# A change to a kernel

A Trainium2 kernel in raw Bass. Each change is traced through the code before it is run; then its result is given, and at the end why.

## The inputs

From the reference program:

~~~python
kernel_name = 'mk_gnn_resnorm_d4_gnn_r32_c1c59d'
~~~

The reference program's inputs, by name, type and shape:

~~~text
x: float32 [3125, 64]
src: int32 [53125]
dst: int32 [53125]
edge_weight: float32 [53125]
edge_weight1: float32 [53125, 1]
node_vec1: float32 [3125, 1]
L0_gnn_W1: float32 [64, 64]
L0_gnn_b1: float32 [64]
L0_gnn_W2: float32 [64, 64]
L0_gnn_b2: float32 [64]
L1_gnn_eW1: float32 [129, 128]
L1_gnn_eb1: float32 [128]
L1_gnn_eW2: float32 [128, 128]
L1_gnn_eb2: float32 [128]
L1_gnn_nW1: float32 [192, 128]
L1_gnn_nb1: float32 [128]
L1_gnn_nW2: float32 [128, 64]
L1_gnn_nb2: float32 [64]
L2_gnn_W1: float32 [64, 1]
L2_gnn_W2: float32 [64, 1]
L2_gnn_W3: float32 [64, 64]
L2_gnn_W4: float32 [64, 192]
L3_gnn_W: float32 [11, 64, 64]
L3_gnn_bias: float32 [64]
~~~

## The kernel

This version passes the check below. Parts that the changes do not touch are left out, as marked.

~~~python
import math
import numpy as np
import concourse.bass as bass
from concourse import mybir
from contextlib import ExitStack, contextmanager
F32, BF16, I32 = mybir.dt.float32, mybir.dt.bfloat16, mybir.dt.int32
ALU = mybir.AluOpType
ACT = mybir.ActivationFunctionType
X = mybir.AxisListType.X
P = 128
V, E, D, H = 3125, 53125, 64, 128
NB = 25
B = V // NB
CH = E // B
W = 18
WIN = P * W
CAP = P
NC = NB + 1
NT = NB * NC
MW = 3128
KMAX = 10
REC = 8
DUP = 4
# ... lines 24 to 32 left out
        self.eng, self.sem, self.base, self.n = eng, sem, 0, 0
# ... lines 34 to 49 left out
def place_edges(nc, a, c, t):
    with ExitStack() as s:
        sb = lambda n, sh, d: s.enter_context(nc.sbuf_tensor(n, sh, d))
        sem = lambda n: s.enter_context(nc.semaphore(n))
# ... lines 54 to 68 left out
        edges_in, pool_edges_in, weights_in, consts = map(sem, ("edges_in", "pool_edges_in", "weights_in", "consts"))
# ... lines 70 to 78 left out
            def _(sp):
                sp.dma_start(dst_i[:], a["dst"].rearrange("(p j) -> p j", p=B)).then_inc(dst_in, 16)
                sp.wait_ge(start_ready, 1)
                load_windows(sp, ew, a["edges"], 0, 9, edges_in)
                sp.wait_ge(edges_in, 16 * 18)
            @block.scalar
            def _(act):
                act.wait_ge(start_ready, 1)
                load_windows(act, ew, a["edges"], 9, 18, edges_in)
# ... lines 88 to 130 left out
            def _(pe):
                pe.wait_ge(counted, 2)
                pe.wait_ge(consts, 2)
                nc.tensor.matmul(ps_cnt[0:1, 0:NB], c.ones[0:B, 0:1], cnt[:], start=True, stop=True
                                 ).then_inc(start_sum, 1)
# ... lines 136 to 149 left out
        two = sb("two", [P, NB * W // 2, NC], BF16)
# ... lines 151 to 249 left out
            def _(pool):
                pool.wait_ge(cast, 2)
                for i in range(2):
                    nc.gpsimd.tensor_tensor(w_rest[i][:], ww[:, :, :, i], rec[:, :, :, 2 + 3 * i], ALU.subtract
                                            ).then_inc(cut, 1)
                pool.wait_ge(cast, 4)
                for i in range(2):
                    nc.gpsimd.tensor_tensor(rec[:, :, :, 4 + 3 * i], w_rest[i][:], rec[:, :, :, 3 + 3 * i],
                                            ALU.subtract)
            @block.sync
            def _(sp):
                load_windows(sp, ww, a["weights"], 0, HALF, weights_in)
                sp.wait_ge(weights_in, 16 * NB)
# ... lines 263 to 276 left out
        HOT = W // 2
# ... lines 278 to 280 left out
        rows = sb("rows", [P, 2, REC // DUP, W, NC * DUP], BF16)
# ... lines 282 to 285 left out
        with nc.Block() as block:
# ... lines 287 to 309 left out
            def _(pe):
                pe.sem_inc(win_used, 2)
                def body(b, k):
                    pe.wait_ge(dve_ready, b + 1)
                    pe.wait_ge(act_ready, b + 1)
                    pe.wait_ge(slot_used, b + 1)
                    for j in range(W):
                        last = nc.tensor.matmul(ps_slot[k][:, 0:NC * REC], ohr[:, k, j, :], rows[:, k, :, j, :],
                                                start=(j == 0), stop=(j == W - 1))
                    last.then_inc(win_used, 1)
                in_pairs(pe, NB, body)
            @block.scalar
            def _(act):
# ... lines 323 to 327 left out
                def body(b, k):
                    act.wait_ge(stage_set, b + 1)
                    act.wait_ge(act_ready, b)
                    for j in range(HOT, W):
                        last = nc.scalar.activation(away[:, j - HOT, :], c.iota1_bf[:], ACT.Abs,
                                                    bias=stage[:, k, j - HOT:j - HOT + 1], scale=-1.0)
# ... lines 334 to 341 left out
def edge_tables(nc, c, t, slots, rows_d):
    with ExitStack() as s:
        sb = lambda n, sh, d: s.enter_context(nc.sbuf_tensor(n, sh, d))
        sem = lambda n: s.enter_context(nc.semaphore(n))
# ... lines 346 to 357 left out
        with nc.Block() as block:
# ... lines 359 to 372 left out
            def _(pool):
                for f in (3, 4):
                    nc.gpsimd.tensor_copy(tab[:, f], field[f]).then_inc(pool_tabbed, 1)
                nc.gpsimd.memset(t.wparts[:, 6, :], 1.0)
# ... lines 377 to 390 left out
            def _(act):
                for f in range(3):
                    nc.scalar.copy(tab[:, f], field[f]).then_inc(tabbed, 1)
                for g in range(4):
                    n = min(8, NC - 8 * g)
                    act.wait_ge(rowed, g + 1)
                    nc.scalar.copy(row_sb[:, 8 * g:8 * g + n, :], ps[g][0:B, 0:n, :]).then_inc(row_out, 1)
            @block.sync
            def _(sp):
                blocks = rows_d.rearrange("(q c r) -> q c r", c=NC, r=P)
                main = rows_d.rearrange("(n u c r) -> u c n r", u=5, c=NC, r=P)
                sp.wait_ge(row_out, 4)
                for u in range(5):
                    sp.dma_start(main[u, 0:NB], row_sb[u * NB:(u + 1) * NB, 0:NB, :]).then_inc(rows_out, 16)
                sp.dma_start(blocks[:, NB, :], row_sb[:, NB, :]).then_inc(rows_out, 16)
                sp.wait_ge(rows_out, 16 * 6)
def l0_inputs(nc, ctx, t):
# ... lines 408 to 435 stand in the diff
                      (w.wd[:], a[n + "eW1"][2 * D].partition_broadcast(P)),
                      (w.eb2[:], a[n + "eb2"].partition_broadcast(P))):
        sp.dma_start(out_, in_).then_inc(w.w_in, 16)
def count_matrices(nc, a, c, t, m2_d, l0):
    with ExitStack() as s:
        sb = lambda n, sh, d: s.enter_context(nc.sbuf_tensor(n, sh, d))
        sem = lambda n: s.enter_context(nc.semaphore(n))
# ... lines 443 to 450 left out
        stored = [sem("panel0_stored"), sem("panel1_stored")]
        padded, staged, hot_ready, counted, moved, added, wdone = map(sem, (
            "padded", "codes_staged", "onehots_ready", "counted", "blocks_moved", "extras_added", "w_summed"))
# ... lines 454 to 456 left out
        with nc.Block() as block:
            @block.gpsimd
            def _(pool):
                nc.gpsimd.memset(t.mat[0:B, :, V:MW], 0.0)
# ... lines 461 to 466 stand in the diff
                dve.sem_inc(added, 1)
# ... lines 468 to 535 left out
            def _(act):
                act.wait_ge(padded, 1)
                def body(b, k):
                    for g, tiles in enumerate(GROUPS):
# ... lines 540 to 543 left out
                        nc.scalar.copy(panel[k][:, tiles[0] * B:(tiles[0] + n) * B], A2[bank][0:B, 0:n * B])
                        nc.scalar.copy(t.mat[0:B, tiles[0]:tiles[0] + n, bass.ds(b * B, B)],
                                       A1[bank][0:B, 0:n * B].rearrange("p (c n) -> p c n", n=B)).then_inc(moved, 1)
# ... lines 547 to 554 stand in the diff
                for g in range(2):
                    load_xT(sp, a, l0, g)
# ... lines 557 to 581 left out
def normalize(nc, dve, S, y, stats, mv, std, rstd, out, var_ready, std_ready, counted=0, known=0, chunks=1,
              chunk_done=None):
# ... lines 584 to 601 left out
def roots(nc, act, c, mv, std, var_ready, std_ready):
    act.wait_ge(var_ready, 1)
    nc.scalar.activation(std[:], mv[:, :, 1], ACT.Sqrt, bias=c.eps[0:B, :]).then_inc(std_ready, 1)
# ... lines 605 to 607 left out
def gcn_layers(nc, a, c, t, l0, l1):
    with ExitStack() as s:
        sb = lambda n, sh, d: s.enter_context(nc.sbuf_tensor(f"L0_{n}", sh, d))
        sem = lambda n: s.enter_context(nc.semaphore(f"L0_{n}"))
        pb = lambda n: s.enter_context(nc.psum_tensor(f"L0_{n}", [P, 512], F32))
        parts = [sb(f"gparts{i}", [B, NB, 3, D], BF16) for i in range(2)]
        xT, W1, W2, b1, b2, groups = l0.xT, l0.W1, l0.W2, l0.b1, l0.b2, l0.groups
# ... lines 615 to 625 stand in the diff
            @block.sync
            def _(sp):
                for g in range(2, len(groups)):
# ... lines 629 to 636 stand in the diff
                    if g >= 2:
                        pe.wait_ge(parts_ready, g - 1)
                    for b in blocks:
                        last = nc.tensor.matmul(psZ[g % 2][0:B, (b % 6) * D:(b % 6 + 1) * D],
                                                xT[g % 2][:, b % 6 * B:(b % 6 + 1) * B],
                                                W1[:], start=True, stop=True)
                    last.then_inc(h_ready, 1)
                pe.wait_ge(parts_ready, len(groups))
                def turn(b):
                    pe.wait_ge(summed, b + 1)
                    if b >= 2:
                        pe.wait_ge(relued, b - 1)
                    nc.tensor.transpose(psT[b % 2][0:D, 0:B], sumr[b % 2][:], c.ident[0:B, 0:B]).then_inc(turned, 1)
                def times_w2(b):
                    pe.wait_ge(relued, b + 1)
                    if b >= 2:
                        pe.wait_ge(parts_ready, len(groups) + b - 1)
                    nc.tensor.matmul(psZ[b % 2][0:B, 0:D], hT[b % 2][:], W2[:], start=True, stop=True
                                     ).then_inc(z_ready, 1)
                for b in range(NB):
                    if b >= 2:
                        pe.wait_ge(summed, b - 1)
                    spread(pe, nc, t.mat, b, parts[0], psA[b % 2]).then_inc(sums, 1)
# ... lines 660 to 666 left out
                pe.wait_ge(parts_ready, len(groups) + NB)
                for b in range(NB):
                    if b >= 2:
                        pe.wait_ge(y2, b - 1)
                    spread(pe, nc, t.mat, b, parts[1], psA[b % 2]).then_inc(sums, 1)
            @block.scalar
            def _(act):
                act.wait_ge(small_in, 64)
                for b in range(NB):
# ... lines 676 to 682 stand in the diff
                S = Steps(dve, step)
                def hidden_parts(b):
                    dve.wait_ge(z_ready, b + 1)
                    dve.wait_ge(parts_ready, len(groups) + b)
                    split(nc, S, lambda r: parts[1][:, b, r, :], psZ[b % 2][0:B, 0:D], rest[:, 0, :]
                          ).then_inc(parts_ready, 1)
                dve.wait_ge(small_in, 64)
                dve.wait_ge(x_in, 16)
                nc.vector.tensor_tensor(t.xb[:], t.xb[:], b2[:].unsqueeze(1).broadcast_to([B, NB, D]), ALU.add
                                        ).then_inc(xb, 1)
                for g, blocks in enumerate(groups):
                    n, b = len(blocks), blocks[0]
                    src = psZ[g % 2][0:B, 0:n * D].rearrange("p (b d) -> p b d", d=D)
                    dve.wait_ge(h_ready, g + 1)
                    if g:
                        dve.wait_ge(parts_ready, g)
                    split(nc, S, lambda r: parts[0][:, b:b + n, r, :], src, rest[:, 0:n, :]).then_inc(parts_ready, 1)
# ... lines 700 to 710 left out
                for b in range(NB):
# ... lines 712 to 716 left out
                    else:
                        dve.wait_ge(y2, b)
                    S(nc.vector.reduce_sum(sumr[k][:], psA[k][0:B, 0:3 * D].rearrange("p (r d) -> p d r", r=3), X))
                    S.wait()
                    nc.vector.tensor_tensor(y[:, b, :], sumr[k][:], t.xb[:, b, :], ALU.add).then_inc(y2, 1)
# ... lines 722 to 725 left out
                dve.wait_ge(y2, NB)
                normalize(nc, dve, S, y, bn, mv, std, rstd, t.xb, var, root, NB - 1, NB - 2
                          ).then_inc(xb, 1)
def edge_network(nc, a, c, t, rows_d, m2_d, w, l2):
    HOT = NC * P
    with ExitStack() as s:
        sb = lambda n, sh, d: s.enter_context(nc.sbuf_tensor(f"L1_{n}", sh, d))
        sem = lambda n: s.enter_context(nc.semaphore(f"L1_{n}"))
        pb = lambda n: s.enter_context(nc.psum_tensor(f"L1_{n}", [P, 512], F32))
# ... lines 735 to 741 stand in the diff
        eWa, eWb, eW2, nWa, nWb, nW2 = w.eWa, w.eWb, w.eW2, w.nWa, w.nWb, w.nW2
        eb1, nb1, nb2, wd, eb2, w_in = w.eb1, w.nb1, w.nb2, w.wd, w.eb2, w.w_in
        wd3 = sb("wd3", [P, 3, H], BF16)
        o += 2 * HOT
# ... lines 746 to 752 stand in the diff
        o += 16 * H
        e2 = [sb(f"e2_{i}", [P, 4 * H], F32)[:] for i in range(2)]
        e2 += [room[:, o + i * 8 * H:o + (i + 1) * 8 * H].bitcast(F32) for i in range(2)]
# ... lines 756 to 758 left out
        aggs = [sb(f"aggs{i}", [H, B], F32) for i in range(2)]
        z1 = sb("z1", [H, B], F32)
# ... lines 761 to 768 stand in the diff
        def load_rows(sp, b, k):
            sp.dma_start(srow[k][:], of_block(0, b).partition_broadcast(P)).then_inc(src_in[k], 16)
            sp.dma_start(drow[k][0:SPAN, :], of_block(1, b).partition_broadcast(SPAN)).then_inc(rows_in[k], 16)
            sp.dma_start(drow[k][SPAN:B, :], of_block(1, b).partition_broadcast(B - SPAN)).then_inc(rows_in[k], 16)
            sp.dma_start(drow[k][B:P, :], rows[2:5, bass.ds(b, 1)].rearrange("f o n -> f (o n)")
# ... lines 774 to 780 left out
        with nc.Block() as block:
# ... lines 782 to 794 stand in the diff
                    if g >= 2:
                        pe.wait_ge(x1t_ready, g - 1)
                    for i, b in enumerate(blocks):
                        last = nc.tensor.transpose(ps_pre[g % 2][0:D, i * P:i * P + B], t.xb[:, b, :],
# ... lines 799 to 804 stand in the diff
                        pe.wait_ge(q_cut, g - 1)
                    for i, b in enumerate(blocks):
                        last = nc.tensor.matmul(ps_z2[g % 2][0:B, i * H:(i + 1) * H], x1T[:, b * B:(b + 1) * B],
                                                eWb[:], start=True, stop=True)
                    last.then_inc(q_ps, 1)
            @block.scalar
            def _(act):
# ... lines 812 to 818 stand in the diff
                    if g < len(tile_groups):
                        act.wait_ge(q_ps, g + 1)
                        nc.scalar.copy(q_part(g, 0), q_sum(g)).then_inc(q_cast, 1)
                    if g >= 1:
                        act.wait_ge(q_cut, g)
                        nc.scalar.copy(q_part(g - 1, 1), q_rest(g - 1)).then_inc(q_cast, 1)
            @block.vector
            def _(dve):
                S = Steps(dve, prep)
                dve.wait_ge(w_in, 16 * 11)
                split(nc, S, lambda r: wd3[:, r, :], wd[:], rest[:, 0:H]).then_inc(wd_set, 1)
                dve.wait_ge(turned, len(tile_groups))
                S(nc.vector.tensor_tensor(t.xb[:], t.xb[:], nb2[:].unsqueeze(1).broadcast_to([B, NB, D]), ALU.add))
                dve.wait_ge(wd_set, 1)
                for g in range(len(tile_groups) + 1):
                    if g < len(tile_groups):
                        dve.wait_ge(q_cast, max(1, 2 * g))
# ... lines 836 to 854 left out
        with nc.Block() as block:
# ... lines 856 to 875 left out
            def _(pe):
# ... lines 877 to 879 left out
                def layer1(b, k, g):
                    bank, tiles = (k * NG + g) % 2, GROUPS[g]
                    lo, hi = tiles[0] * P, (tiles[-1] + 1) * P
# ... lines 883 to 998 left out
            def _(dve):
# ... lines 1000 to 1083 left out
                S.n = 3 * (NB + 1)
                normalize(nc, dve, S, t.xa, bn, mv, std, rstd, t.xb, var, root, NB - 1)
# ... lines 1086 to 1099 stand in the diff
def message_layer(nc, a, c, t, m2_d, l2):
    with ExitStack() as s:
        sb = lambda n, sh, d: s.enter_context(nc.sbuf_tensor(f"L2_{n}", sh, d))
        sem = lambda n: s.enter_context(nc.semaphore(f"L2_{n}"))
# ... lines 1104 to 1111 stand in the diff
        sumr = [sb(f"sumr{i}", [B, D], F32) for i in range(2)]
        rest = sb("rest", [B, 4, D], F32)
        old = lambda lo, hi: t.src1[0:B, lo * NB:hi * NB].rearrange("p (b s) -> p b s", s=hi - lo)
        bn, mv = old(0, 6), old(6, 8)
# ... lines 1116 to 1124 stand in the diff
        cols = lambda g: slice(groups[g][0] * B, (groups[g][-1] + 1) * B)
        z_of = lambda g: psZ[g % 2][0:B, 0:len(groups[g]) * 2 * D].rearrange("p (b d) -> p b d", d=2 * D)
# ... lines 1127 to 1135 stand in the diff
                    nc.gpsimd.tensor_scalar(nv, nv, c.sign[D:D + 2, :], 0.0, ALU.mult, ALU.max).then_inc(nv_set, 1)
            @block.scalar
            def _(act):
                for b in range(HEAD, NB):
                    for to, of in spans(t.mat[:, b, :], m2_d[b]):
                        act.dma_start(to, of).then_inc(tail_in, 16)
                def keep_columns(g):
                    n = len(groups[g])
# ... lines 1144 to 1150 stand in the diff
                for g, blocks in enumerate(groups):
                    if g + 1 < len(groups):
                        keep_columns(g + 1)
                    act.wait_ge(hmu_ps, g + 1)
                    nc.scalar.activation(feat[0:D, cols(g)], psM[g % 2][0:D, 0:len(blocks) * B], ACT.Relu
                                         ).then_inc(hmut, 1)
                roots(nc, act, c, mv, std, var, root)
            @block.tensor
            def _(pe):
                def turn(g):
                    if g >= 2:
                        pe.wait_ge(x2t, g - 1)
                    for i, b in enumerate(groups[g]):
                        last = nc.tensor.transpose(psT[g % 2][0:D, i * P:i * P + B], t.xb[:, b, :], c.ident[0:B, 0:B])
                    last.then_inc(turned, 1)
                turn(0)
                pe.wait_ge(w_in, 16 * 7)
                pe.wait_ge(w_set, 1)
                nc.tensor.matmul(psG[0:D + 2, 128:128 + D], w1pm[:], W4a[:], start=True, stop=True)
                for i in range(2):
                    last = nc.tensor.matmul(psG[0:B, i * D:(i + 1) * D], w2pm[:, i, :], W4b[:], start=True,
                                            stop=True)
                last.then_inc(g_ps, 1)
                def hidden(g):
                    n = len(groups[g])
                    pe.wait_ge(x2t, g + 1)
                    if g >= 2:
                        pe.wait_ge(hmut, g - 1)
# ... lines 1179 to 1184 stand in the diff
                    k, n = g % 2, len(blocks)
                    if g + 2 < len(groups):
# ... lines 1187 to 1189 left out
                    if g >= 2:
                        pe.wait_ge(parts_ready, g - 1)
                    pe.wait_ge(nv_set, g + 1)
                    pe.wait_ge(hmut, g + 1)
# ... lines 1194 to 1197 left out
                    last.then_inc(z_ps, 1)
                pe.wait_ge(tail_in, 32 * (NB - HEAD))
                pe.wait_ge(parts_ready, len(groups))
# ... lines 1201 to 1205 left out
            def _(dve):
# ... lines 1207 to 1232 left out
                for b in range(NB):
# ... lines 1234 to 1244 left out
                    v.scalar_tensor_tensor(t.xa[:, b, :], r, 0.0, t.xb[:, b, :], ALU.max, ALU.add).then_inc(kept, 1)
                    if b >= 1:
                        S(v.bn_stats(bn[:, b - 1, :], t.xa[:, b - 1, :]))
# ... lines 1248 to 1250 left out
                normalize(nc, dve, S, t.xa, bn, mv, std, rstd, t.xb, var, root, NB - 1, NB - 2)
def polynomial_layer(nc, a, c, t, out):
    with ExitStack() as s:
        sb = lambda n, sh, d: s.enter_context(nc.sbuf_tensor(f"L3_{n}", sh, d))
# ... lines 1255 to 1264 stand in the diff
        bn, mv = old(0, 6), old(6, 8)
        std, rstd = t.src1[0:B, 8 * NB:9 * NB], t.src1[0:B, 9 * NB:10 * NB]
        scaled = t.src1[0:B, 10 * NB:10 * NB + 4 * D].rearrange("p (b d) -> p b d", d=D)
        x_last = t.src1[0:B, 10 * NB + 4 * D:10 * NB + 6 * D]
        psA = [pb(f"psA{i}") for i in range(2)]
        psX = [pb(f"psX{i}") for i in range(6)]
# ... lines 1271 to 1279 stand in the diff
        y = t.xa
        PER = 4
# ... lines 1282 to 1297 stand in the diff
                    n = len(blocks)
                    if g == 2:
# ... lines 1300 to 1306 stand in the diff
                    last = scale_weights(k)
                last.then_inc(wk_set, 1)
                def stage(first):
                    for i in range(2):
                        nc.scalar.copy(wk[:, i * D:(i + 1) * D],
                                       Wk[:, bass.ds(first + i, 1), :].rearrange("p o d -> p (o d)")
                                       ).then_inc(wk_staged, 1)
                act.wait_ge(wk_set, 2)
                stage(KMAX - 2)
                with act.Fori(0, KMAX - 2, 2) as it:
                    it = it.with_bounds(min_val=0, max_val=KMAX - 4)
                    act.wait_ge(sums, NB * it + NB + 1)
                    stage(KMAX - 4 - it)
                roots(nc, act, c, mv, std, var, root)
            @block.tensor
            def _(pe):
                def turn(g):
                    if g >= 2:
                        pe.wait_ge(x3t, g - 1)
# ... lines 1326 to 1331 stand in the diff
                pe.wait_ge(wk_set, 1)
                for g, blocks in enumerate(groups):
                    if g + 2 < len(groups):
                        turn(g + 2)
                    pe.wait_ge(x3t, g + 1)
                    if g >= 2:
                        pe.wait_ge(parts_ready, 4 * (g - 1))
                    for i, b in enumerate(blocks):
                        last = nc.tensor.matmul(psY[g % 2][0:B, i * D:(i + 1) * D], x3T[:, b * B:(b + 1) * B],
                                                Wk[:, KMAX, :], start=True, stop=True)
                    last.then_inc(y_ps, 1)
                pe.sem_inc(sums, 1)
                pe.wait_ge(parts_ready, NB)
                def products(it):
                    pe.wait_ge(wk_staged, it + 2)
                    pe.wait_ge(xw_used, NB * it + 1)
# ... lines 1348 to 1452 left out
def edge_sums(nc, name, g, table, pick, node, acc):
    C = D + 3
    with ExitStack() as s:
        sb = lambda n, sh, d: s.enter_context(nc.sbuf_tensor(f"{name}_{n}", sh, d))
        pick_i, node_f, rows = sb("pick_i", [B, 1], I32), sb("node_f", [B, 1], F32), sb("rows", [B, C], F32)
# ... lines 1458 to 1486 left out
            def _(pool):
                with pool.Fori(0, CH) as it:
                    pool.wait_ge(staged, it + 1)
                    nc.gpsimd.tensor_tensor(turn[:], g.ident[0:B, 0:1], g.ident[0:B, 0:1], ALU.add
                                            ).then_inc(turns, 1)
                    nc.gpsimd.indirect_dma_start(
                        out=rows[:, 0:D], out_offset=None, in_=table,
                        in_offset=bass.IndirectOffsetOnAxis(ap=pick_i[:, 0:1], axis=0)).then_inc(gathered, 16)
            @block.tensor
            def _(pe):
                with pe.Fori(0, CH) as it:
                    pe.wait_ge(gathered, 16 * it + 16)
                    pe.wait_ge(hot_ready, it + 1)
                    for k, blocks in enumerate(banks):
                        for i, b in enumerate(blocks):
                            last = nc.tensor.matmul(ps[0:B, k, i * C:(i + 1) * C], g.hot[:, b * B:(b + 1) * B],
                                                    rows[:], start=True, stop=True)
                    last.then_inc(product, 1)
def edge_network_sums(nc, g, p_table, q_table, wd, eb1, eb2, eW2, acc):
    with ExitStack() as s:
        sb = lambda n, sh, d: s.enter_context(nc.sbuf_tensor(f"EN_{n}", sh, d))
# ... lines 1508 to 1553 left out
            def _(pool):
                with pool.Fori(0, CH) as it:
                    pool.wait_ge(staged, it + 1)
                    nc.gpsimd.tensor_tensor(turn[:], g.ident[0:B, 0:1], g.ident[0:B, 0:1], ALU.add
                                            ).then_inc(turns, 1)
                    nc.gpsimd.indirect_dma_start(
                        out=pre[:], out_offset=None, in_=p_table,
                        in_offset=bass.IndirectOffsetOnAxis(ap=src_i[:, 0:1], axis=0)).then_inc(gathered, 16)
                    nc.gpsimd.indirect_dma_start(
                        out=q[:], out_offset=None, in_=q_table,
                        in_offset=bass.IndirectOffsetOnAxis(ap=dst_i[:, 0:1], axis=0)).then_inc(gathered, 16)
            @block.scalar
            def _(act):
                with act.Fori(0, CH) as it:
                    act.wait_ge(summed, 3 * it + 3)
                    nc.scalar.activation(h1[:], pre[:], ACT.Silu).then_inc(h1_ready, 1)
                    act.wait_ge(turned, it + 1)
                    nc.scalar.copy(h1T[:], ps_t[:, 0:B]).then_inc(h1t_ready, 1)
                    act.wait_ge(z2_ready, it + 1)
                    nc.scalar.activation(h2[:], z2[:], ACT.Silu).then_inc(h2_ready, 1)
# ... lines 1574 to 1590 left out
def node_product(nc, name, g, terms, out, bias):
    with ExitStack() as s:
# ... lines 1593 to 1599 left out
        staged, turned, rows_t, product, kept = s.enter_context(cleared_semaphores(
# ... lines 1601 to 1603 left out
            def _(dve):
                dve.sem_inc(kept, 1)
                with dve.Fori(0, NB) as b:
                    dve.wait_ge(kept, b + 1)
                    for (rows, w), st in zip(terms, staged_rows):
                        last = nc.vector.tensor_copy(
                            st[:], rows[:, bass.ds(b, 1), 0:w.shape[0]].rearrange("p o d -> p (o d)"))
                    last.then_inc(staged, 1)
                    dve.wait_ge(product, b + 1)
                    nc.vector.tensor_tensor(out[:, bass.ds(b, 1), :].rearrange("p o d -> p (o d)"), ps[0:B, 0:N],
                                            bias, ALU.add).then_inc(kept, 1)
# ... lines 1615 to 1628 left out
            def _(act):
                with act.Fori(0, NB) as b:
                    act.wait_ge(turned, b + 1)
                    for rt, pt in zip(rowsT, ps_t):
                        last = nc.scalar.copy(rt[:], pt[0:rt.shape[0], 0:B])
                    last.then_inc(rows_t, 1)
# ... lines 1635 to 1637 left out
        def _(sp):
            sp.dma_start(table.rearrange("(b p) d -> p b d", p=B), rows).then_inc(stored, 16)
            sp.wait_ge(stored, 16)
def add_and_normalize(nc, name, c, g, x, y):
    with ExitStack() as s:
        step, var, root = s.enter_context(cleared_semaphores(nc, name, "norm_step", "var_ready", "std_ready"))
        with nc.Block() as block:
            @block.vector
            def _(dve):
                S = Steps(dve, step)
                S(nc.vector.tensor_tensor(y[:], y[:], x[:], ALU.add))
                normalize(nc, dve, S, y, g.bn, g.mv, g.std, g.rstd, x, var, root).then_inc(root, 1)
            @block.scalar
            def _(act):
                roots(nc, act, c, g.mv, g.std, var, root)
def any_order(nc, a, c, x, y, out):
    with ExitStack() as s:
        sb = lambda n, sh, d: s.enter_context(nc.sbuf_tensor(f"any_{n}", sh, d))
# ... lines 1656 to 1691 left out
            def _(sp):
                sp.dma_start(edges[:], a["edges"].rearrange("(p j) -> p j", p=B)).then_inc(loaded, 16)
                sp.dma_start(w[:], a["weights"].rearrange("(p j) -> p j", p=B)).then_inc(loaded, 16)
                sp.dma_start(x[:], a["x"].rearrange("(b p) d -> p b d", p=B)).then_inc(loaded, 16)
                with nc.allow_non_contiguous_dma("one load of a column"):
                    sp.dma_start(nv[:], a["node_vec1"].rearrange("(b p) -> p b", p=B)).then_inc(loaded, 16)
                for k in tables:
                    sp.dma_start(tables[k][0][:], tables[k][1]).then_inc(loaded, 16)
            @block.gpsimd
            def _(pool):
                nc.gpsimd.iota(g.nodes[:], [[1, V]], base=0, channel_multiplier=0,
                               allow_small_or_imprecise_dtypes=True)
                nc.gpsimd.memset(nothing[:], 0.0)
                nc.gpsimd.memset(g.own[:, :, 2], 1.0)
# ... lines 1706 to 1720 left out
                    v.tensor_scalar(tb("Wk")[:, k, :], tb("Wk")[:, k, :], inv, None, ALU.mult)
# ... lines 1722 to 1726 left out
            def _(dve):
                nc.vector.tensor_scalar(y[:], y[:], 0.0, None, ALU.max)
# ... lines 1729 to 1740 left out
            def _(act):
                nc.scalar.activation(z_out[:], z[:], ACT.Silu)
# ... lines 1743 to 1749 left out
            def _(dve):
                S, v = Steps(dve, step), nc.vector
                S(v.tensor_scalar(hmu[:], hmu[:], 0.0, None, ALU.max))
                S(v.tensor_tensor(hx[:], nv[:].unsqueeze(2).broadcast_to([B, NB, D]), wide(tb("w1r")[:]), ALU.mult))
                S(v.tensor_scalar(w2pm[:, 0, :], tb("w2r")[:], 0.0, None, ALU.max))
                S(v.tensor_scalar(w2pm[:, 1, :], tb("w2r")[:], -1.0, 0.0, ALU.mult, ALU.max))
                S.wait()
                v.tensor_scalar(hx[:], hx[:], 0.0, None, ALU.max)
# ... lines 1758 to 1762 left out
            def _(dve):
                S, v = Steps(dve, step), nc.vector
                for i, to in enumerate((he, side)):
                    S(v.tensor_tensor(to, acc[:, :, D + i:D + i + 1].broadcast_to([B, NB, D]), wide(w2pm[:, i, :]),
                                      ALU.mult))
                S.wait()
                v.tensor_tensor(he, he, side, ALU.add)
# ... lines 1770 to 1791 left out
            def _(act):
                act.wait_ge(step, 1)
                nc.scalar.activation(root_deg[:], dinv[:], ACT.Sqrt).then_inc(droot, 1)
# ... lines 1795 to 1800 left out
                def _(dve):
                    nc.vector.tensor_tensor(hx[:], y[:], each, ALU.mult)
# ... lines 1803 to 1805 left out
            with cleared_semaphores(nc, f"any_term{k}", "step") as (step,), nc.Block() as block:
                @block.vector
                def _(dve):
                    S, v = Steps(dve, step), nc.vector
                    S(v.tensor_tensor(hx[:], acc[:, :, 0:D], each, ALU.mult))
                    S(v.tensor_tensor(hmu[:], hmu[:], y[:], ALU.subtract))
                    S.wait()
                    v.tensor_tensor(y[:], hx[:], hmu[:], ALU.add)
        with nc.Block() as block:
            @block.vector
            def _(dve):
                nc.vector.tensor_tensor(y[:], y[:], wide(tb("bias")[:]), ALU.add)
# ... lines 1818 to 1821 left out
def program(nc, a, out):
    with ExitStack() as ctx:
        sb = lambda n, sh, d: ctx.enter_context(nc.sbuf_tensor(n, sh, d))
# ... lines 1825 to 1835 left out
        t.xa, t.xb = sb("xa", [B, NB, D], F32), sb("xb", [B, NB, D], F32)
        with ExitStack() as right:
# ... lines 1838 to 1844 left out
            with nc.If(placed == E):
                with ExitStack() as fast:
                    t.mat = fast.enter_context(nc.sbuf_tensor("mat", [P, NB, MW], BF16))
                    with ExitStack() as early2:
                        l2 = l2_weights(nc, early2)
                        with ExitStack() as early:
                            l0 = l0_inputs(nc, early, t)
                            count_matrices(nc, a, c, t, m2_d, l0)
                            right.close()
                            l1 = l1_weights(nc, early)
# ... lines 1855 to 1883 left out
~~~

## The check

Each version is built for the chip and then run in the instruction-level simulator with its race detector on. The run must end, and the outputs must be finite and agree with the reference within bounds. A version can fail by a data race, a semaphore race, a deadlock, NaN or inf, wrong values, a read of memory that it has not written, or a refusal by the build. The simulator fills memory that was never written with NaN and refuses most reads of bytes that still belong to an earlier tile.

## Change 1, to the kernel above

~~~diff
--- before.py
+++ after.py
@@ -408,28 +408,28 @@
     sb = lambda n, sh, d: ctx.enter_context(nc.sbuf_tensor(f"L0_{n}", sh, d))
     sem = lambda n: ctx.enter_context(nc.semaphore(f"L0_{n}"))
     l = Bag()
-    l.W1, l.W2, l.b1, l.b2 = sb("W1", [D, D], F32), sb("W2", [D, D], F32), sb("b1", [D, 1], F32), sb("b2", [B, D], F32)
+    l.W1, l.W2, l.b1, l.b2 = sb("W1", [B, D], F32), sb("W2", [P, D], F32), sb("b1", [D, 1], F32), sb("b2", [B, D], F32)
     l.groups = [range(g, min(g + 6, NB)) for g in range(0, NB, 6)]
-    xa = t.xa[0:D].rearrange("p b d -> p (b d)")
+    xa = t.xa[:].rearrange("p b d -> p (b d)")
     l.xT = [xa[:, i * 6 * B:(i + 1) * 6 * B] for i in range(2)]
     l.small_in, l.x_in, l.xT_in = sem("small_in"), sem("x_in"), [sem("xT0_in"), sem("xT1_in")]
     return l
 def load_xT(sp, a, l, g):
     lo, hi = l.groups[g][0] * B, (l.groups[g][-1] + 1) * B
-    sp.dma_start(l.xT[g % 2][:, 0:hi - lo], a["xT"][:, lo:hi]).then_inc(l.xT_in[g % 2], 16)
+    sp.dma_start(l.xT[g % 2][0:D, 0:hi - lo], a["xT"][:, lo:hi]).then_inc(l.xT_in[g % 2], 16)
 def l1_weights(nc, ctx):
     sb = lambda n, sh, d: ctx.enter_context(nc.sbuf_tensor(f"L1_{n}", sh, d))
     w = Bag()
-    w.eWa, w.eWb, w.eW2 = sb("eWa", [D, H], F32), sb("eWb", [D, H], F32), sb("eW2", [H, H], F32)
-    w.nWa, w.nWb, w.nW2 = sb("nWa", [D, H], F32), sb("nWb", [H, H], F32), sb("nW2", [H, D], F32)
+    w.eWa, w.eWb, w.eW2 = sb("eWa", [P, H], F32), sb("eWb", [P, H], F32), sb("eW2", [H, H], F32)
+    w.nWa, w.nWb, w.nW2 = sb("nWa", [P, H], F32), sb("nWb", [H, H], F32), sb("nW2", [H, D], F32)
     w.eb1, w.nb1, w.nb2 = sb("eb1", [H, 1], F32), sb("nb1", [H, 1], F32), sb("nb2", [B, D], F32)
     w.wd, w.eb2 = sb("wd", [P, H], F32), sb("eb2", [P, H], F32)
     w.w_in = ctx.enter_context(nc.semaphore("L1_weights_in"))
     return w
 def load_l1_weights(sp, a, w):
     n = "L1_gnn_"
-    for out_, in_ in ((w.eWa[:], a[n + "eW1"][0:D]), (w.eWb[:], a[n + "eW1"][D:2 * D]), (w.eW2[:], a[n + "eW2"]),
-                      (w.nWa[:], a[n + "nW1"][0:D]), (w.nWb[:], a[n + "nW1"][D:D + H]), (w.nW2[:], a[n + "nW2"]),
+    for out_, in_ in ((w.eWa[0:D], a[n + "eW1"][0:D]), (w.eWb[0:D], a[n + "eW1"][D:2 * D]), (w.eW2[:], a[n + "eW2"]),
+                      (w.nWa[0:D], a[n + "nW1"][0:D]), (w.nWb[:], a[n + "nW1"][D:D + H]), (w.nW2[:], a[n + "nW2"]),
                       (w.eb1[:], a[n + "eb1"].rearrange("(d o) -> d o", o=1)),
                       (w.nb1[:], a[n + "nb1"].rearrange("(d o) -> d o", o=1)),
                       (w.nb2[:], a[n + "nb2"].partition_broadcast(B)),
@@ -461,6 +461,9 @@
                 for k in range(2):
                     nc.gpsimd.memset(panel[k][:, V:MW], 0.0)
                 nc.gpsimd.memset(t.wsum[:], 0.0).then_inc(padded, 1)
+                pool.wait_ge(padded, 1)
+                for rows in (l0.W1[D:B], l0.W2[D:P], l0.xT[0][D:B], l0.xT[1][D:B]):
+                    nc.gpsimd.memset(rows, 0.0)
             @block.vector
             def _(dve):
                 dve.wait_ge(padded, 1)
@@ -547,8 +550,8 @@
                 in_pairs(act, NB, body)
             @block.sync
             def _(sp):
-                sp.dma_start(l0.W1[:], a["L0_gnn_W1"]).then_inc(l0.small_in, 16)
-                sp.dma_start(l0.W2[:], a["L0_gnn_W2"]).then_inc(l0.small_in, 16)
+                sp.dma_start(l0.W1[0:D], a["L0_gnn_W1"]).then_inc(l0.small_in, 16)
+                sp.dma_start(l0.W2[0:D], a["L0_gnn_W2"]).then_inc(l0.small_in, 16)
                 sp.dma_start(l0.b1[:], a["L0_gnn_b1"].rearrange("(d o) -> d o", o=1)).then_inc(l0.small_in, 16)
                 sp.dma_start(l0.b2[:], a["L0_gnn_b2"].partition_broadcast(B)).then_inc(l0.small_in, 16)
                 sp.dma_start(t.xb[:], a["x"].rearrange("(b p) d -> p b d", p=B)).then_inc(l0.x_in, 16)
@@ -615,11 +618,11 @@
         small_in, x_in, xT_in = l0.small_in, l0.x_in, l0.xT_in
         rest = sb("rest", [B, 6, D], F32)
         sumr = [sb(f"sumr{i}", [B, D], F32) for i in range(2)]
-        hT = [sb(f"hT{i}", [D, B], F32) for i in range(2)]
+        hT = [sb(f"hT{i}", [P, B], F32) for i in range(2)]
         bn, mv, std, rstd = norm_buffers(sb)
         psA, psT, psZ = ([pb(f"{n}{i}") for i in range(2)] for n in ("psA", "psT", "psZ"))
-        h_ready, parts_ready, sums, summed, turned, relued, z_ready, step, xb, y2, var, root = map(
-            sem, ("h_ready", "parts_ready", "sums_ready", "sum_kept",
+        zeroed, h_ready, parts_ready, sums, summed, turned, relued, z_ready, step, xb, y2, var, root = map(
+            sem, ("zeroed", "h_ready", "parts_ready", "sums_ready", "sum_kept",
                   "turned", "hidden_ready", "z_ready", "gcn_step", "x_bias", "rows_done", "var_ready", "std_ready"))
         y = t.xa
         with nc.Block() as block:
@@ -629,8 +632,15 @@
                     sp.wait_ge(h_ready, g - 1)
                     load_xT(sp, a, l0, g)
                 load_l1_weights(sp, a, l1)
+            @block.gpsimd
+            def _(pool):
+                nc.gpsimd.memset(hT[0][D:P], 0.0).then_inc(zeroed, 1)
+                nc.gpsimd.memset(hT[1][D:P], 0.0).then_inc(zeroed, 1)
+                for w in (l1.eWa, l1.eWb, l1.nWa):
+                    nc.gpsimd.memset(w[D:P], 0.0)
             @block.tensor
             def _(pe):
+                pe.wait_ge(zeroed, 2)
                 pe.wait_ge(small_in, 64)
                 for g, blocks in enumerate(groups):
                     pe.wait_ge(xT_in[g % 2], 16 * (g // 2 + 1))
@@ -676,7 +686,7 @@
                     act.wait_ge(turned, b + 1)
                     if b >= 2:
                         act.wait_ge(z_ready, b - 1)
-                    nc.scalar.activation(hT[b % 2][:], psT[b % 2][0:D, 0:B], ACT.Relu, bias=b1[:]).then_inc(relued, 1)
+                    nc.scalar.activation(hT[b % 2][0:D], psT[b % 2][0:D, 0:B], ACT.Relu, bias=b1[:]).then_inc(relued, 1)
                 roots(nc, act, c, mv, std, var, root)
             @block.vector
             def _(dve):
@@ -735,7 +745,7 @@
         room = t.mat[:, HEAD:NB, :].rearrange("p a b -> p (a b)")
         q = room[:, 0:NB * 3 * H].rearrange("p (b r h) -> p b r h", r=3, h=H)
         o = NB * 3 * H
-        x1T = room[0:D, o:o + 2 * (NB + 1) * B].bitcast(F32)
+        x1T = room[:, o:o + 2 * (NB + 1) * B].bitcast(F32)
         o += 2 * (NB + 1) * B
         srow = [room[:, o + i * HOT:o + (i + 1) * HOT] for i in range(2)]
         drow = [sb(f"drow{i}", [P, HOT], BF16) for i in range(2)]
@@ -746,7 +756,7 @@
         rest = room[:, o:o + 8 * H].bitcast(F32)
         rest2 = room[:, o + 8 * H:o + 16 * H].bitcast(F32)
         pp = [sb(f"pp{i}", [B, 3, H], BF16) for i in range(2)]
-        xs = [sb(f"xs{i}", [D, B], F32) for i in range(2)]
+        xs = [sb(f"xs{i}", [P, B], F32) for i in range(2)]
         codes = [sb(f"scodes{i}", [P, NC], F32) for i in range(2)]
         hot = [sb(f"hot{i}", [P, 4, B], F32) for i in range(2)]
         e1 = [sb("e1", [H, 4 * P], F32), rest2]
@@ -761,8 +771,8 @@
         bn, mv, std, rstd = norm_buffers(sb)
         ps_pre, ps_z2, ps_agg = ([pb(f"{n}{i}") for i in range(2)] for n in ("ps_pre", "ps_z2", "ps_agg"))
         ps_n, ps_p = pb("ps_n"), pb("ps_p")
-        turned, x1t_ready, q_ps, q_cast, q_cut, q_done, prep, wd_set, q_tail = map(sem, (
-            "x1_turned", "x1T_ready", "q_ready", "q_cast", "q_cut", "q_split", "prep_step", "wd_parts", "q_tail"))
+        zeroed, mix_clear, turned, x1t_ready, q_ps, q_cast, q_cut, q_done, prep, wd_set, q_tail = map(sem, (
+            "zeroed", "mix_clear", "x1_turned", "x1T_ready", "q_ready", "q_cast", "q_cut", "q_split", "prep_step", "wd_parts", "q_tail"))
         rows_in, src_in = [sem("rows0_in"), sem("rows1_in")], [sem("src0_in"), sem("src1_in")]
         rows = rows_d.rearrange("(f b n) -> f b n", f=5, b=NB)
         of_block = lambda f, b: rows[f, bass.ds(b, 1)].rearrange("o n -> (o n)")
@@ -782,13 +792,18 @@
             @block.sync
             def _(sp):
                 load_rows(sp, 0, 0)
+                sp.wait_ge(mix_clear, 1)
                 load_l2_weights(sp, a, l2)
                 sp.wait_ge(wd_set, 1)
                 sp.dma_start(q[B:P], wd3[B:P].unsqueeze(1).broadcast_to([3, NB, 3, H])).then_inc(q_tail, 16)
                 sp.wait_ge(q_tail, 16)
             @block.gpsimd
             def _(pool):
-                nc.gpsimd.memset(x1T[:, NB * B:], 0.0)
+                nc.gpsimd.memset(l2.mix[D:P], 0.0).then_inc(mix_clear, 1)
+                nc.gpsimd.memset(l2.W3T[D:P], 0.0)
+                nc.gpsimd.memset(x1T[D:P], 0.0).then_inc(zeroed, 1)
+                pool.wait_ge(zeroed, 1)
+                nc.gpsimd.memset(x1T[0:D, NB * B:], 0.0)
             @block.tensor
             def _(pe):
                 for g, blocks in enumerate(tile_groups):
@@ -799,6 +814,7 @@
                                                    c.ident[0:B, 0:B])
                     last.then_inc(turned, 1)
                 pe.wait_ge(w_in, 16 * 11)
+                pe.wait_ge(zeroed, 1)
                 for g, blocks in enumerate(tile_groups):
                     pe.wait_ge(x1t_ready, g + 1)
                     if g >= 2:
@@ -812,7 +828,7 @@
                 for g, blocks in enumerate(tile_groups):
                     act.wait_ge(turned, g + 1)
                     n = len(blocks)
-                    nc.scalar.copy(x1T[:, 4 * g * B:(4 * g + n) * B].rearrange("p (b n) -> p b n", n=B),
+                    nc.scalar.copy(x1T[0:D, 4 * g * B:(4 * g + n) * B].rearrange("p (b n) -> p b n", n=B),
                                    ps_pre[g % 2][0:D, 0:n * P].rearrange("p (b n) -> p b n", n=P)[:, :, 0:B]
                                    ).then_inc(x1t_ready, 1)
                 for g in range(len(tile_groups) + 1):
@@ -1086,14 +1102,14 @@
 def l2_weights(nc, ctx):
     sb = lambda n, sh, d: ctx.enter_context(nc.sbuf_tensor(f"L2_{n}", sh, d))
     w = Bag()
-    w.W3T, w.W4a, w.W4b = (sb(n, [D, D], F32) for n in ("W3T", "W4a", "W4b"))
+    w.W3T, w.W4a, w.W4b = sb("W3T", [P, D], F32), sb("W4a", [D, D], F32), sb("W4b", [D, D], F32)
     w.w1c, w.w2c = sb("w1c", [D, 1], F32), sb("w2c", [D, 1], F32)
-    w.mix = sb("mix", [D + 2, 2 * D], F32)
+    w.mix = sb("mix", [P, 2 * D], F32)
     w.w_in = ctx.enter_context(nc.semaphore("L2_weights_in"))
     return w
 def load_l2_weights(sp, a, w):
     n = "L2_gnn_"
-    for out_, in_ in ((w.W3T[:], a["W3T"]), (w.W4a[:], a["W4T"][0:D]), (w.W4b[:], a["W4T"][D:2 * D]),
+    for out_, in_ in ((w.W3T[0:D], a["W3T"]), (w.W4a[:], a["W4T"][0:D]), (w.W4b[:], a["W4T"][D:2 * D]),
                       (w.mix[0:D, 0:D], a["W4T"][2 * D:3 * D]), (w.w1c[:], a[n + "W1"]), (w.w2c[:], a[n + "W2"]),
                       (w.mix[D:D + 2, D:2 * D], a[n + "W1"].rearrange("d o -> (d o)").partition_broadcast(2))):
         sp.dma_start(out_, in_).then_inc(w.w_in, 16)
@@ -1104,8 +1120,8 @@
         pb = lambda n: s.enter_context(nc.psum_tensor(f"L2_{n}", [P, 512], F32))
         parts = sb("parts", [B, NB, 3, D], BF16)
         base = sb("base", [B, NB, D], F32)
-        x2T = [sb(f"x2T{i}", [D, 4 * B], F32) for i in range(2)]
-        feat = sb("feat", [D + 2, V], F32)
+        x2T = [sb(f"x2T{i}", [P, 4 * B], F32) for i in range(2)]
+        feat = sb("feat", [P, V], F32)
         mix, W3T, W4a, W4b, w1c, w2c, w_in = l2.mix, l2.W3T, l2.W4a, l2.W4b, l2.w1c, l2.w2c, l2.w_in
         w1pm, w2pm, ge = sb("w1pm", [D, D + 2], F32), sb("w2pm", [D, 2, B], F32), sb("ge", [B, 2, D], F32)
         we = sb("we", [B, NB, 2], F32)
@@ -1116,9 +1132,9 @@
         std, rstd = t.src1[0:B, 8 * NB:9 * NB], t.src1[0:B, 9 * NB:10 * NB]
         psT, psM, psZ = ([pb(f"{n}{i}") for i in range(2)] for n in ("psT", "psM", "psZ"))
         psG = pb("psG")
-        (nv_in, tail_in, turned, x2t, hmu_ps, hmut, z_ps, parts_ready, nv_set, w_set, g_ps, g_set, sums,
+        (feat_clear, zeroed, nv_in, tail_in, turned, x2t, hmu_ps, hmut, z_ps, parts_ready, nv_set, w_set, g_ps, g_set, sums,
          kept, var, root, step) = map(sem, (
-             "nv_in", "tail_in", "x2_turned", "x2T_ready", "hmu_product", "hmuT_ready", "z_product",
+             "feat_clear", "zeroed", "nv_in", "tail_in", "x2_turned", "x2T_ready", "hmu_product", "hmuT_ready", "z_product",
              "parts_ready", "nv_set", "w_parts", "g_product", "g_set", "sums_ready", "rows_kept", "var_ready",
              "std_ready", "msg_step"))
         groups = [range(g, min(g + 4, NB)) for g in range(0, NB, 4)]
@@ -1127,9 +1143,13 @@
         with nc.Block() as block:
             @block.sync
             def _(sp):
+                sp.wait_ge(feat_clear, 1)
                 sp.dma_start(feat[D:D + 2, :], a["node_vec1"].partition_broadcast(2)).then_inc(nv_in, 16)
             @block.gpsimd
             def _(pool):
+                for i in range(2):
+                    nc.gpsimd.memset(x2T[i][D:P], 0.0).then_inc(zeroed, 1)
+                nc.gpsimd.memset(feat[D:P], 0.0).then_inc(feat_clear, 1)
                 pool.wait_ge(nv_in, 16)
                 for g in range(len(groups)):
                     nv = feat[D:D + 2, cols(g)]
@@ -1144,7 +1164,7 @@
                     act.wait_ge(turned, g + 1)
                     if g >= 2:
                         act.wait_ge(hmu_ps, g - 1)
-                    nc.scalar.copy(x2T[g % 2][:, 0:n * B].rearrange("p (b n) -> p b n", n=B),
+                    nc.scalar.copy(x2T[g % 2][0:D, 0:n * B].rearrange("p (b n) -> p b n", n=B),
                                    psT[g % 2][0:D, 0:n * P].rearrange("p (b n) -> p b n", n=P)[:, :, 0:B]
                                    ).then_inc(x2t, 1)
                 keep_columns(0)
@@ -1179,6 +1199,7 @@
                     nc.tensor.matmul(psM[g % 2][0:D, 0:n * B], W3T[:], x2T[g % 2][:, 0:n * B], start=True, stop=True
                                      ).then_inc(hmu_ps, 1)
                 turn(1)
+                pe.wait_ge(zeroed, 2)
                 hidden(0)
                 pe.wait_ge(g_set, 1)
                 for g, blocks in enumerate(groups):
@@ -1255,10 +1276,10 @@
         sem = lambda n: s.enter_context(nc.semaphore(f"L3_{n}"))
         pb = lambda n: s.enter_context(nc.psum_tensor(f"L3_{n}", [P, 512], F32))
         parts = [sb(f"parts{i}", [B, NB, 3, D], BF16) for i in range(2)]
-        x3T = sb("x3T", [D, V], F32)
-        Wk, bias, w_in = sb("Wk", [D, KMAX + 1, D], F32), sb("bias", [B, D], F32), sem("weights_in")
+        x3T = sb("x3T", [P, V], F32)
+        Wk, bias, w_in = sb("Wk", [P, KMAX + 1, D], F32), sb("bias", [B, D], F32), sem("weights_in")
         some, root_deg, scale = sb("some", [B, NB], F32), sb("root_deg", [B, NB], F32), sb("scale", [B, NB], F32)
-        wk = sb("wk", [D, 2 * D], F32)
+        wk = sb("wk", [P, 2 * D], F32)
         safe, scale2 = sb("safe", [B, NB], F32), sb("scale2", [B, NB], F32)
         sumr, diff, rest = ([sb(f"{n}{i}", [B, D], F32) for i in range(2)] for n in ("sumr", "diff", "rest"))
         old = lambda lo, hi: t.src1[0:B, lo * NB:hi * NB].rearrange("p (b s) -> p b s", s=hi - lo)
@@ -1271,9 +1292,9 @@
         psT, psY = psX[0:2], psX[2:4]
         product_of = lambda b: (psX[b // 4][0:B, b % 4 * 2 * D:(b % 4 + 1) * 2 * D] if b < 24 else
                                 psA[0][0:B, 256:256 + 2 * D])
-        (turned, x3t, wk_set, wk_staged, last_kept, deg_set, droot, scaled_in, y_ps, parts_ready, sums, bank_free, xw_ready, xw_used, var,
+        (zeroed, turned, x3t, wk_set, wk_staged, last_kept, deg_set, droot, scaled_in, y_ps, parts_ready, sums, bank_free, xw_ready, xw_used, var,
          root, step, written, stored) = map(sem, (
-             "x3_turned", "x3T_ready", "Wk_scaled", "wk_staged", "last_kept", "deg_set", "deg_root", "x3_scaled", "y_product", "parts_ready",
+             "zeroed", "x3_turned", "x3T_ready", "Wk_scaled", "wk_staged", "last_kept", "deg_set", "deg_root", "x3_scaled", "y_product", "parts_ready",
              "sums_ready", "bank_read", "xw_ready", "xw_used", "var_ready", "std_ready", "poly_step", "out_written",
              "out_stored"))
         groups = [range(g, min(g + 4, NB)) for g in range(0, NB, 4)]
@@ -1282,16 +1303,21 @@
         with nc.Block() as block:
             @block.sync
             def _(sp):
-                sp.dma_start(Wk[:], a["L3_gnn_W"].rearrange("k i o -> i k o")).then_inc(w_in, 16)
+                sp.dma_start(Wk[0:D], a["L3_gnn_W"].rearrange("k i o -> i k o")).then_inc(w_in, 16)
                 sp.dma_start(bias[:], a["L3_gnn_bias"].partition_broadcast(B)).then_inc(w_in, 16)
                 rows = out.rearrange("(b p) d -> p b d", p=B)
                 for i, blocks in enumerate(halves(2)):
                     sp.wait_ge(written, i + 1)
                     sp.dma_start(rows[:, blocks], t.xb[:, blocks]).then_inc(stored, 16)
                 sp.wait_ge(stored, 32)
+            @block.gpsimd
+            def _(pool):
+                nc.gpsimd.memset(Wk[D:P], 0.0).then_inc(zeroed, 1)
+                nc.gpsimd.memset(x3T[D:P], 0.0).then_inc(zeroed, 1)
             @block.scalar
             def _(act):
-                scale_weights = lambda k: nc.scalar.mul(Wk[:, k, :], Wk[:, k, :], 1.0 / math.factorial(k))
+                scale_weights = lambda k: nc.scalar.mul(Wk[0:D, k, :], Wk[0:D, k, :], 1.0 / math.factorial(k))
+                act.wait_ge(zeroed, 2)
                 act.wait_ge(deg_set, 1)
                 nc.scalar.activation(root_deg[:], safe[:], ACT.Sqrt).then_inc(droot, 1)
                 for g, blocks in enumerate(groups):
@@ -1300,7 +1326,7 @@
                         act.wait_ge(w_in, 32)
                         scale_weights(KMAX).then_inc(wk_set, 1)
                     act.wait_ge(turned, g + 1)
-                    nc.scalar.copy(x3T[:, 4 * g * B:(4 * g + n) * B].rearrange("p (b n) -> p b n", n=B),
+                    nc.scalar.copy(x3T[0:D, 4 * g * B:(4 * g + n) * B].rearrange("p (b n) -> p b n", n=B),
                                    psT[g % 2][0:D, 0:n * P].rearrange("p (b n) -> p b n", n=P)[:, :, 0:B]
                                    ).then_inc(x3t, 1)
                 for k in range(1, KMAX):
@@ -1326,6 +1352,7 @@
                     for i, b in enumerate(groups[g]):
                         last = nc.tensor.transpose(psT[g % 2][0:D, i * P:i * P + B], y[:, b, :], c.ident[0:B, 0:B])
                     last.then_inc(turned, 1)
+                pe.wait_ge(zeroed, 2)
                 pe.wait_ge(scaled_in, 1)
                 turn(0)
                 turn(1)
~~~

### Trace

1. The diff, in order.
- `l0_inputs`: `W1` to `[B, D]`, `W2` to `[P, D]`, `xT` over all 125 rows of `t.xa`. `load_xT` writes rows 0:D.
- `l1_weights`: `eWa`, `eWb`, `nWa` to P rows, DMAs into 0:D.
- `count_matrices`: Pool waits `padded`, clears the upper rows of `W1`, `W2`, `xT[0]`, `xT[1]`. SP loads `W1[0:D]`, `W2[0:D]`.
- `gcn_layers`: `hT` to P rows, semaphore `zeroed`, a Pool block of five memsets, a PE wait, ReLU into `hT[0:D]`.
- `edge_network`: `x1T` and `xs` over P rows, `zeroed` and `mix_clear`, Pool memsets, an SP wait, a PE wait, the copy into `x1T[0:D]`.
- `l2_weights`: `W3T` and `mix` to P rows.
- `message_layer`: `x2T` and `feat` to P rows, `feat_clear` and `zeroed`, with waits on SP and PE.
- `polynomial_layer`: `x3T`, `Wk`, `wk` to P rows, `zeroed`, a Pool block, waits on ACT and PE.

2. Space. Every widened tensor keeps its free size: `feat` stays 3125 * 4 bytes and `x3T` likewise. A tensor with fewer partitions already reserves its bytes on all 128, so no allocation grows.

3. Layer 0, first product. The operands are `xT[g % 2][:, ...]`, 125 rows, and `W1[:]`, B = 125 rows, so the contraction sizes agree. Who writes rows 64..124? Pool does, with `memset(rows, 0.0)` on `l0.W1[D:B]` and both `xT[i][D:B]`. Each `xT` holds 6 * 125 = 750 columns, so the two cover 0..1499 of the 1600 in `t.xa`. The loads for g = 0, 1 and later g = 2, 3, 4 touch rows 0..63 only, so the zeros survive the last group (block 24, columns 0..124 of slot 0).

4. Are these Pool memsets ordered before PE reads them? They carry no increment, but they sit in the `nc.Block()` of `count_matrices` and PE reads in the block of `gcn_layers`. The same reliance on the block's end carries the printed `memset(t.wparts[:, 6, :], 1.0)`. Within the block the DMAs write 0..63 and the memsets 64 and up, with no shared byte. `pool.wait_ge(padded, 1)` follows Pool's own increment on `wsum`, so it is met.

5. Does `y = t.xa` overwrite rows of `xT` while PE still reads them? `y[:, b, :]` is written after a sum, the sums come after PE's `wait_ge(parts_ready, len(groups))`, and the last split needs the last `h_ready`. All `xT` reads are over by then.

6. Layer 0, second product. `hT[b % 2][:]` and `W2[:]` are both 128 rows. Pool adds 1 to `zeroed` for each half, and PE waits for 2 at the head of its stream. ReLU writes `hT[0:D]`, disjoint from the memset. `W2[D:P]` was cleared in the earlier block. The unpacking has 13 names on the left and 13 strings.

7. Layer 1 weights. In the `gcn_layers` block Pool clears `eWa[D:P]`, `eWb[D:P]`, `nWa[D:P]`, while SP writes rows 0:D of the same tensors. `nWb` is `[H, H]`, with 128 rows loaded. Reads come in the next function. All four operands hold data on every row.

8. Edge network. Does widening `x1T` to all rows of `room` overlap another view? It takes 2 * 26 * 125 = 6500 bf16 columns, and `o += 2 * (NB + 1) * B` is unchanged, so `srow` starts after it and `q` ends before it. Pool clears `x1T[D:P]` over all columns, increments `zeroed`, waits for it, then clears `x1T[0:D, NB * B:]`. ACT copies into 0:D, columns 0..3124, so neither Pool write meets it. PE waits `zeroed` before `matmul(..., x1T[:, b * B:(b + 1) * B], eWb[:])`; for b = 0, 12, 24 the last column is 124, 1624, 3124, all covered. Both operands have 128 rows.

9. `xs` is now 128 rows. Its writer and reader are left out. The printed fact is that `x1T` has 128 defined rows by the end of the preparation block, matching a whole-row copy into `xs[k]` and a product with the 128-row `eWa`.

10. `mix`. The memset of `mix[D:P]` covers rows 64 and 65, which a DMA later writes at `mix[D:D + 2, D:2 * D]`. Are they ordered? The memset carries `.then_inc(mix_clear, 1)` and SP executes `sp.wait_ge(mix_clear, 1)` before `load_l2_weights`. It is Pool's first instruction, so nothing can block it and no cycle forms with `wd_set`. `W3T[D:P]` is disjoint from the DMA into `W3T[0:D]`. The semaphore lists count 11 and 11.

11. Message layer. `feat[D:P]` is cleared, then `feat_clear` releases SP, whose DMA fills rows 64 and 65. Pool waits `nv_in` at 16, works on those rows and raises `nv_set`. PE waits `nv_set >= g + 1`, which also places the memset before its reads; `hmut` covers rows 0:D. `x2T[0]` and `x2T[1]` give `zeroed` = 2, and PE waits 2 before `hidden(0)`; `W3T[:]` and `x2T[g % 2][:, ...]` have 128 rows each. The lists count 19 and 19. The z product and the writers of the rest of `mix` are left out; `mix` and `feat` were both D + 2 rows and are both 128 now, and rows 66..127 of each are zero.

12. Could an unprinted access to whole `mix[:]` meet a D + 2 row partner such as `psG[0:D + 2, ...]`? Those lines are left out and no mismatch is printed, so this stays an open risk only.

13. Polynomial layer. Pool clears `Wk[D:P]` and `x3T[D:P]`, giving `zeroed` = 2. The `Wk` DMA and `scale_weights` use 0:D. ACT waits 2 before `stage`, which copies 128 rows of `Wk` to 128 rows of `wk`; the first call takes orders 8 and 9, the last 0 and 1, all cleared. PE waits 2 before `turn(0)`, ahead of `x3T[:, ...]` with `Wk[:, KMAX, :]`. Pool waits on nothing, so no hang. The lists count 20 and 20.

14. Legality. The new memsets start at partition 64 or 0, write SBUF only, and reach 61 or 64 rows upward. The Trainium skill's PSUM page bars GpSimd from PSUM, and no new Pool operand is there. The outputs keep their PSUM rows and columns; only the contraction grows, with zeros on both sides, so values are unchanged.

15. Forecast. No printed fault appears. The riskiest new access is the `mix` row 64..65 DMA over a fresh memset, closed by `sp.wait_ge(mix_clear, 1)`. The remaining doubt is in unprinted users of `mix` and `xs`. A pass is expected.

Verdict before the run: it passes the check (chance of passing: 85 in 100).

### Result

The version passed the check. It also gave the right result on a Trainium2 chip.

## Why change 1 passed

A near version failed with a data race:

~~~text
RaceCondition: Serialization hazard (Pool instruction with Q7 core 4 writing SBUF partitions 64-79 then Pool instruction with Q7 core 0 writing SBUF partitions 64-79): the earlier instruction is Pool instruction #35 and engine Pool is only synchronized with Pool instructions through #31 when the current instruction issues; two Q7 cores both reading, or both writing, the same 16 SBUF partitions at the same time can corrupt data and hang the Pool engine (seen on trn2 hardware). Make the Pool engine wait for the earlier instruction's completion before it issues the current one.
Earlier instruction:
[cut]
~~~

From that version to this one:

~~~diff
--- before.py
+++ after.py
@@ -462,4 +462,5 @@
                     nc.gpsimd.memset(panel[k][:, V:MW], 0.0)
                 nc.gpsimd.memset(t.wsum[:], 0.0).then_inc(padded, 1)
+                pool.wait_ge(padded, 1)
                 for rows in (l0.W1[D:B], l0.W2[D:P], l0.xT[0][D:B], l0.xT[1][D:B]):
                     nc.gpsimd.memset(rows, 0.0)
@@ -800,7 +801,8 @@
             def _(pool):
                 nc.gpsimd.memset(l2.mix[D:P], 0.0).then_inc(mix_clear, 1)
+                nc.gpsimd.memset(l2.W3T[D:P], 0.0)
+                nc.gpsimd.memset(x1T[D:P], 0.0).then_inc(zeroed, 1)
+                pool.wait_ge(zeroed, 1)
                 nc.gpsimd.memset(x1T[0:D, NB * B:], 0.0)
-                nc.gpsimd.memset(x1T[D:P], 0.0).then_inc(zeroed, 1)
-                nc.gpsimd.memset(l2.W3T[D:P], 0.0)
             @block.tensor
             def _(pe):
~~~

The easiest place to break was the Pool stream of `count_matrices`. `nc.gpsimd.memset(t.wsum[:], 0.0)` is followed by `nc.gpsimd.memset(rows, 0.0)` on `l0.W1[D:B]`, whose operand starts at partition 64.

Pool's Q7 cores are counted from the operand's start partition. A memset that starts at 0 has core 4 write partitions 64-79; one that starts at 64 has core 0 write them. The buffers differ, but the 16 partitions are the same.

The rule that decides the case comes from the message: two Q7 cores must not both write, or both read, the same 16 partitions at once, and Pool must wait for the earlier instruction's completion. The Trainium skill's GPSIMD reference adds that consecutive Pool instructions are no barrier between the cores.

Here the `wsum` memset carries `.then_inc(padded, 1)` and `pool.wait_ge(padded, 1)` stands before the loop. The near version lacks that wait, and its message names exactly core 4, then core 0, on 64-79. The message's printed part does not name the buffers, and the shape of `wsum` is left out, so the pair is likely one of the memsets before the loop and the first one in it. The four loop memsets all start at 64, so each core keeps its partitions among them.

The trace in hindsight. The outcome was right, but the risk that the near version exposes was never named. Step 4 quoted the deciding line and read it only as a wait that "is met"; its purpose, keeping differently started Pool memsets apart, was not seen. Step 14 noted that memsets "start at partition 64 or 0" and drew nothing about Q7 cores from it. Step 15 ranked the `mix` DMA as the riskiest access; `sp.wait_ge(mix_clear, 1)` does order it.

Steps 9, 11 and 12 rested on left-out users of `xs` and `mix`; the pass settles those doubts for the checked run, and the right result on the chip agrees.

To carry over. When Pool memsets on a partition slice such as `[D:P]` are added after Pool instructions with another start partition, map each operand's Q7 cores from its own start and check for a completion wait wherever different cores write the same 16 partitions, even in different buffers.
